# A change to a kernel

A Trainium2 kernel in raw Bass. Each change is traced through the code before it is run; then its result is given, and at the end why.

## The inputs

From the reference program:

~~~python
kernel_name = 'mk_lm_tower_d1_tok_ids768_r4_3c4454'
~~~

The reference program's inputs, by name, type and shape:

~~~text
x: int32 [2, 2048]
L0_tok_color_W: float32 [4, 64]
L0_tok_shape_W: float32 [4, 64]
L0_tok_quantity_W: float32 [4, 64]
L0_tok_special_W: float32 [6, 192]
L0_attn_norm1_w: float32 [192]
L0_attn_in_proj_w: float32 [192, 920]
L0_attn_conv_w: float32 [512, 4]
L0_attn_conv_b: float32 [512]
L0_attn_dt_bias: float32 [24]
L0_attn_A_log: float32 [24]
L0_attn_D: float32 [24]
L0_attn_out_proj_w: float32 [384, 192]
L0_attn_norm2_w: float32 [192]
L0_attn_w_gate: float32 [192, 768]
L0_attn_w_up: float32 [192, 768]
L0_attn_w_down: float32 [768, 192]
L0_ffn_gate_weight: float32 [8, 192]
L0_ffn_gate_bias: float32 [8]
L0_ffn_w1: float32 [8, 128, 192]
L0_ffn_w2: float32 [8, 192, 128]
L0_ffn_w3: float32 [8, 128, 192]
L0_ffn_sw1: float32 [128, 192]
L0_ffn_sw2: float32 [192, 128]
L0_ffn_sw3: float32 [128, 192]
~~~

## The kernel

This version passes the check below. Parts that the changes do not touch are left out, as marked.

~~~python
from contextlib import ExitStack
import concourse.bass as bass
from concourse import mybir
ALU = mybir.AluOpType
ACT = mybir.ActivationFunctionType
AX_X = mybir.AxisListType.X
F32 = mybir.dt.float32
F16 = mybir.dt.float16
BF16 = mybir.dt.bfloat16
I32 = mybir.dt.int32
U32 = mybir.dt.uint32
NB = 2
L = 2048
Q = 128
NC = L // Q
D = 192
DH, DT = 128, D - 128
V = 70
DI = 384
NH, HD = 24, 16
NS = 64
KC = 4
NM = (DI + 2 * NS) // 128
DM = 768
NF = DM // 128
# ... lines 26 to 48 left out
EMB_SCALE = float(D) ** 0.5
PRE_V, FRONT_V, BACK_V = 3, 11, 23
PRE_P, DECAY_P = 1, 7
def later(c):
    return not (isinstance(c, int) and c == 0)
# ... lines 54 to 63 left out
def program(nc, tokens, position, table, weights, norms, conv_w, conv_b, shared_rows, d_skip, w_out, w_down,
            w2, identity, lower_ones, triangle_rows, exponent_rows, pair_rows, spread_rows, out):
    with ExitStack() as ctx:
        def sb(name, shape, dt=F32):
            return ctx.enter_context(nc.sbuf_tensor(name, shape, dt))
        def sem(name):
            return ctx.enter_context(nc.semaphore(name))
# ... lines 71 to 77 left out
        cw_ = sb("cw_", [128, NM, KC])
# ... lines 79 to 85 left out
        aexp = sb("aexp", [128, NH])
        dsk = sb("dsk", [128, KT])
        skip = sb("skip", [128, KT, 128])
        spread16 = sb("spread16", [128, KT, 2, 128], F16)
        wo = sb("wo", [128, DI // 128, D])
        wd = sb("wd", [128, NF, D])
        w2t = sb("w2t", [128, NE + 1, D])
        idf = sb("idf", [128, 128])
        id16 = sb("id16", [128, 128], F16)
        upper = sb("upper", [128, 128])
        triangles = sb("triangles", [128, 2, 128], F16)
# ... lines 97 to 105 stand in the diff
        mv = sb("mv", [128, NB, 2])
        var0 = sb("var0", [128, NB])
        r0 = sb("r0", [128, NB])
        uc = sb("uc", [128, NB, D])
        u_t = sb("u_t", [128, NB, D, 2], F16)
        u_h = sb("u_h", [128, 2, NB * Q], F16)
        u_l = sb("u_l", [128, NB * Q], F16)
        h0 = sb("h0", [128, NB, D])
        xr = sb("xr", [128, NM, NB, KC - 1 + Q])
        warm = sb("warm", [128, 4])
# ... lines 116 to 155 left out
        sg = sb("sg", [128, 4, NB * Q])
        sgf = sb("sgf", [128, 2, NB * Q])
        gt = sb("gt", [128, NF, NB * Q])
# ... lines 159 to 184 left out
        hh = w_raw[:, 0:NHH * NB * Q].rearrange("p (s t) -> p s t", s=NHH)
        NWT = 5
        at = NHH * NB * Q
        wt_out = w_raw[:, at:at + NWT * NB * D].rearrange("p (s b d) -> p s b d", s=NWT, b=NB)
        at += NWT * NB * D
        acc = w_raw[:, at:at + NB * D].rearrange("p (b d) -> p b d", b=NB)
        assert at + NB * D <= COLS
        sums = nc.dram_tensor("sums", (4, 16 * NB * 2 * Q), F16, kind="Internal").ap()
        bank = [ctx.enter_context(nc.psum_tensor(f"bank{i}", [128, 512], F32)) for i in range(8)]
        p_pair = bank[0:2]
# ... lines 195 to 200 stand in the diff
        w_in_hi, w_in_lo, w_rest_hi, w_rest_lo = sem("w_in_hi"), sem("w_in_lo"), sem("w_rest_hi"), sem("w_rest_lo")
        w_last_hi, w_last_lo = sem("w_last_hi"), sem("w_last_lo")
        passed = sem("passed")
        tokens_in, position_in = sem("tokens_in"), sem("position_in")
        row_ready, emb_in, h0_ready, stat_ready, r0_ready = (sem(n) for n in (
            "row_ready", "emb_in", "h0_ready", "stat_ready", "r0_ready"))
        uc_ready, uh_ready, ul_ready, uh_turned, ul_turned, u_hi_ready, u_lo_ready = (sem(n) for n in (
            "uc_ready", "uh_ready", "ul_ready", "uh_turned", "ul_turned", "u_hi_ready", "u_lo_ready"))
        pre_v, front_v, back_v, pre_p, front_p, back_a = (sem(n) for n in (
            "pre_v", "front_v", "back_v", "pre_p", "front_p", "back_a"))
        h0_copied = sem("h0_copied")
        x_done = [sem(f"x_done{i}") for i in range(2)]
        z_done = [sem(f"z_done{i}") for i in range(2)]
        xr_ready = [sem(f"xr_ready{i}") for i in range(2)]
        dx_ready, dn_ready, de_ready, dl_ready, pab_ready = (sem(n) for n in (
            "dx_ready", "dn_ready", "de_ready", "dl_ready", "pab_ready"))
        am_ready = sem("am_ready")
        xa_ready, halo_kept, xs_ready, b_ready = (sem(n) for n in (
            "xa_ready", "halo_kept", "xs_ready", "b_ready"))
# ... lines 220 to 243 left out
        gu_done, sg_ready, gt_ready = sem("gu_done"), sem("sg_ready"), sem("gt_ready")
# ... lines 245 to 253 left out
        p_ex = [p_out[(e + 1) % 2] for e in range(NP + 2)] + [p_pair[1], p_pair[0]]
        p_gu = (p_pair[0], p_pair[1], p_d0, p_d1, p_pair[0], p_pair[1], p_y, p_pair[1], p_pair[0])
        p_gu_a = (p_pair[0], p_pair[1], p_d0, p_d1, p_pair[0], p_pair[1], p_pair[0], p_pair[1], p_pair[0])
        before_a = (None, None, None, None, 0, 1, 4, 5, 6)
        p_gu_b = (p_d0, p_d1, p_y, p_misc, p_d0, p_d1, p_y, p_d0, p_d1)
# ... lines 259 to 270 left out
        def run(eng, ramp, body, finale):
            ramp()
            body(2, 1, 0)
            with eng.Fori(1, NC - 2) as i:
                body(i + 2, i + 1, i)
            finale(NC - 2, NC - 1)
        @block.sync
        def _(sp):
            def load_weights():
                part = slice(0, COL_G)
                sp.dma_start(w_raw[:, part], weights[0:DH, part]).then_inc(in_w, 16)
                sp.dma_start(wt_raw[:, part], weights[DH:DH + 128, part]).then_inc(in_w, 16)
                sp.dma_start(nrm[:], norms).then_inc(in_w, 16)
            def load_small():
                small = [(cw_[:], conv_w), (cb_[:], conv_b), (shared[:], shared_rows.partition_broadcast(128)),
                         (dsk[:], d_skip), (spread16[0:64], spread_rows), (triangles[:], triangle_rows), (upper[:], lower_ones)]
                assert len(small) == N_SMALL
                for dst, src in small:
                    sp.dma_start(dst, src).then_inc(in_small, 16)
            def load_rows():
                sp.dma_start(ri[:], exponent_rows).then_inc(in_rows, 16)
                sp.dma_start(lj[64:128], pair_rows).then_inc(in_rows, 16)
            def load_columns(part, done):
                sp.dma_start(w_raw[:, part], weights[0:DH, part]).then_inc(done, 16)
                sp.dma_start(wt_raw[:, part], weights[DH:DH + 128, part]).then_inc(done, 16)
            def load_last():
# ... lines 297 to 307 stand in the diff
                settle(sp)
                sp.dma_start(pos[:], position[bass.ds(c * Q, Q), :]).then_inc(position_in, 16)
            def sums_in_rows(c):
                if not later(c):
                    sp.wait_ge(in_rows, 16 * N_ROWS)
                sp.wait_ge(lj_ready, c + 1)
                settle(sp)
                sp.dma_start(sums.rearrange("g (r n) -> (g r) n", r=16), lj[0:64].rearrange("r b f i -> r (b f i)"))\
                    .then_inc(sums_out, 16)
                sp.wait_ge(sums_out, c * 16 + 16)
                settle(sp)
                if later(c):
                    sp.wait_ge(d_done, c * NR)
                settle(sp)
                sp.dma_start(ri[HF:HF + 4].rearrange("g r b f i -> g (r b f i)"), sums[:, 0:HF * NB * 2 * Q])\
                    .then_inc(ri_in, 16)
            def store(c):
                sp.wait_ge(out_sum, c * ND + ND)
                settle(sp)
                sp.dma_start(out[:, bass.ds(c * Q, Q), :].rearrange("b t d -> t b d"), acc[:]).then_inc(out_written, 16)
            def body(p, f, b):
                if p is not None:
                    load_tokens(p + 1)
                    load_position(p)
                    sums_in_rows(p)
                if b is not None:
                    store(b)
            def finale(a, b):
# ... lines 336 to 351 stand in the diff
            load_small()
            run(sp, ramp, body, finale)
            sp.wait_ge(out_written, 16 * NC)
        @block.gpsimd
        def _(pool):
            pool.memset(mhalf[:], -0.5).then_inc(setup_p, 1)
            def rsqrt(c, ready, src, scale, bias, mid, dst, chain, steps, k, done):
                pool.wait_ge(ready, c + 1)
                settle(pool)
# ... lines 361 to 379 stand in the diff
                if later(c):
                    pool.wait_ge(hm_ready, c)
                pool.wait_ge(h0_ready, c + 1)
                settle(pool)
                pool.tensor_copy(h0[:], h0_next[:]).then_inc(h0_copied, 1)
            def halo(c):
                pool.wait_ge(xa_ready, c + 1)
                settle(pool)
                pool.tensor_copy(xr[:, :, :, 0:KC - 1], xr[:, :, :, Q:Q + KC - 1]).then_inc(halo_kept, 1)
            def weighted_x(c, b):
# ... lines 390 to 394 left out
                pool.tensor_tensor(xw[:, b].rearrange("p (g o d) -> p g o d", o=2, d=HD), blocks,
                                   wend[:, b, :].rearrange("p (g o) -> p g o", o=2).unsqueeze(3)
                                   .to_broadcast([128, NH // 2, 2, HD]), ALU.mult).then_inc(xw_ready[b], 1)
            def decayed(c, b):
# ... lines 399 to 403 left out
                pool.tensor_tensor(sv_, sv_, eend[:, b, :].unsqueeze(2).to_broadcast([128, NH, HD]), ALU.mult)\
                    .then_inc(s_decayed[b], 1)
            def gate(c, b):
# ... lines 407 to 409 left out
                pool.tensor_tensor(y[:, b], y[:, b], zs[:, :, b, :], ALU.mult).then_inc(y_ready[b], 1)
# ... lines 411 to 417 left out
            def steps_decay(c):
# ... lines 419 to 426 left out
                pool.tensor_tensor(ap_[:], dt_[:], aexp[:].unsqueeze(1).to_broadcast([128, NB, NH]), ALU.mult).then_inc(decay_p, 1)
# ... lines 428 to 458 left out
            def finale(a, b):
# ... lines 460 to 463 left out
                keep(b)
                gate(b, 0)
                norm2(a)
                gate(b, 1)
                mixed(b)
                experts(a, None)
                norm2(b)
                experts(b, None)
            def norm2(b):
                rsqrt(b, stat2_ready, mv2[:, :, 1], 1.0, 1e-5, var2[:], r2[:], front_p, 1, 1, r2_ready)
            def last_weights(hi, raw):
                x = slice(COL_E, COLS)
                pool.wait_ge(in_experts, 32)
# ... lines 477 to 482 stand in the diff
                pool.memset(xd[:], 0.0).then_inc(setup_p, 1)
# ... lines 484 to 492 stand in the diff
                halo(0)
                weighted_x(0, 0)
                weighted_x(0, 1)
                decayed(0, 0)
                steps_decay(1)
                gate(0, 0)
                decayed(0, 1)
                gate(0, 1)
                halo(1)
                last_weights(w_hi, w_raw)
                last_weights(wt_hi, wt_raw)
            def body(p, f, b):
# ... lines 505 to 508 left out
                if f is not None:
                    pool.wait_ge(vl_turned, b + 1)
                    decayed(f, 0)
                    keep(f)
                    gate(f, 0)
                if p is not None:
                    pre(p)
                    embed(p + 1)
                norm2(b)
                if f is not None:
                    pool.wait_ge(xnt_done, b + 1)
                    decayed(f, 1)
                    gate(f, 1)
                if p is not None:
                    steps_decay(p)
                experts(b, p)
            run(pool, ramp, body, finale)
            pool.wait_ge(emb_in, 32 * (NC + 1))
        @block.scalar
        def _(act):
            act.wait_ge(in_first, 16)
            act.copy(id16[:], idf[:]).then_inc(setup_a, 1)
            act.wait_ge(in_w, 48)
            act.activation(w_hi[:, 0:COL_G], w_raw[:, 0:COL_G], ACT.Copy, scale=nrm[:, 0:1]).then_inc(w_in_hi, 1)
            act.activation(wt_hi[:, 0:COL_G], wt_raw[:, 0:COL_G], ACT.Copy, scale=nrm[:, 1:2]).then_inc(w_in_hi, 1)
            act.wait_ge(in_small, 16 * N_SMALL)
            act.activation(aexp[:], alog, ACT.Exp).then_inc(setup_a, 1)
            def split(c, done, src, hi, taken, head, tail):
                act.wait_ge(done, c + 1)
                if later(c):
                    act.wait_ge(taken[0], c * taken[1])
                act.copy(hi[:, 0, :], src[:, 0:NB * Q]).then_inc(head, 1)
# ... lines 541 to 549 left out
            def convolved_in(c, i, src=p_d):
# ... lines 551 to 554 left out
                act.copy(xr[:, 2 * i:2 * i + 2, :, KC - 1:KC - 1 + Q],
                         src[i][:].rearrange("p (m b t) -> p m b t", m=2, b=NB)).then_inc(xr_ready[i], 1)
            def first_tap(c, i):
# ... lines 558 to 561 left out
                for m in (2 * i, 2 * i + 1):
                    ins = act.activation(xa[:, m], xr[:, m, :, 0:Q], ACT.Identity, bias=cb_[:, m:m + 1],
                                         scale=cw_[:, m, 0:1])
                ins.then_inc(tap_ready[i], 1)
            def gates(c, i, src=(p_y, p_misc)):
# ... lines 567 to 570 left out
                act.activation(zs[:, t], src[i][:, 0:(t.stop - t.start) * NB * Q]
                               .rearrange("p (k b t) -> p k b t", b=NB, t=Q), ACT.Silu).then_inc(zs_ready[i], 1)
            def convolved_first(c):
                act.wait_ge(front_v, c * FRONT_V + 2 * (KC - 1))
# ... lines 575 to 577 left out
                act.activation(xs[:, 0:2], xa[:, 0:2], ACT.Silu).then_inc(xs_first, 1)
            def convolved_rest(c):
# ... lines 580 to 585 left out
                act.activation(xs[:, 2:NM], xa[:, 2:NM], ACT.Silu).then_inc(xs_ready, 1)
                act.activation(bc[NS:128], xa[0:NS, KT], ACT.Silu).then_inc(b_ready, 1)
# ... lines 588 to 606 left out
            def operands(c, src=p_misc):
# ... lines 608 to 614 left out
            def decays(c, src=p_misc):
# ... lines 616 to 646 left out
            def mixed(c, src=p_out[0]):
# ... lines 648 to 654 left out
                        .then_inc(back_a, 1)
                act.wait_ge(back_a, c * 2 + 2)
                act.activation(vv[:], ss[:], ACT.Copy, scale=1.0 / D, bias=1e-6).then_inc(vv_ready, 1)
            def mixed_norm(c, src=p_out[0]):
                act.wait_ge(rm_ready, c + 1)
                if later(c):
                    act.wait_ge(vl_turned, c)
                for b in range(NB):
                    ins = act.activation(v_t[:, b, :, 0], src[:, b * D:(b + 1) * D], ACT.Copy, scale=rm[:, b:b + 1])
                ins.then_inc(vh_ready, 1)
# ... lines 665 to 676 stand in the diff
                        pre_split(p)
            def route(c, src=p_out[0]):
                act.wait_ge(router_done, c + 1)
                if later(c):
                    act.wait_ge(cw_ready, c)
                act.activation(th[:], src[:, 0:NB * NE].rearrange("p (b e) -> p b e", b=NB), ACT.Tanh, scale=0.5)\
                    .then_inc(th_ready, 1)
            def pre_high(c):
                act.wait_ge(uc_ready, c + 1)
                act.wait_ge(r0_ready, c + 1)
# ... lines 687 to 691 left out
            def pre_split(c, src=p_misc):
                high_in(c, uh_turned, src, u_h, (z_done[0], 1), u_hi_ready)
# ... lines 694 to 707 left out
            def expert_gate(c, e, src):
# ... lines 709 to 711 left out
                elif e < 2:
                    act.wait_ge(gt_ready, c * NF + NF - 1 + e)
                elif later(c):
                    act.wait_ge(hh_ready, c * NX)
                act.activation(sg[:, e % 4, :], src[e][:, 0:NB * Q], ACT.Silu).then_inc(sx_ready, 1)
# ... lines 717 to 739 left out
            def finale(a, b):
# ... lines 741 to 743 left out
                act.activation(warm[:, 0:1], mhalf[:, 0:1], ACT.Silu)
# ... lines 745 to 747 left out
                act.activation(warm[:, 0:1], mhalf[:, 0:1], ACT.Silu)
                def mlp_gate(f):
                    act.wait_ge(gu_done, b * NF + f + 1)
                    if f >= 2:
                        act.wait_ge(gt_ready, b * NF + f - 1)
                    act.activation(sgf[:, f % 2, :], p_d[f % 2][:, 0:NB * Q], ACT.Silu).then_inc(sg_ready, 1)
# ... lines 754 to 756 left out
                mixed(b, p_misc)
                expert_gate(a, 2, p_gu_a)
                mixed_norm(b, p_misc)
# ... lines 760 to 762 left out
                high_in(b, vh_turned, p_y, v_h, (gu_done, NF), v_hi_ready)
# ... lines 764 to 770 left out
                for f in range(2, NF):
# ... lines 772 to 776 left out
                route(b, p_misc)
# ... lines 778 to 781 left out
            def split_v(b):
                high_in(b, vh_turned, p_out[1], v_h, (gu_done, NF), v_hi_ready)
            def split_x(b):
                split(b, xnt_done, p_out[1], x_h, (h13_done, NX), x_hi_ready, x_hi_tail)
            def ramp():
                pre_high(0)
                pre_split(0)
# ... lines 789 to 795 left out
                pre_split(1, p_out[1])
                gates(0, 1)
                gates(0, 0)
                operands(0, p_pair[1])
                convolved_first(0)
                convolved_rest(0)
                convolved_in(1, 0, p_out)
                act.wait_ge(setup_p, SETUP_P)
                act.activation(warm[:, 1:2], mhalf[:, 0:1], ACT.Exp)
                b_on_tokens(0)
                to_ends(0, p_pair[1])
# ... lines 807 to 811 left out
                convolved_in(1, 1, p_out)
# ... lines 813 to 819 left out
                operands(1, p_out[0])
                act.activation(warm[:, 2:3], mhalf[:, 0:1], ACT.Silu)
                convolved_first(1)
                convolved_rest(1)
                gates(1, 1, p_pair)
                gates(1, 0, p_pair)
                act.activation(warm[:, 3:4], mhalf[:, 0:1], ACT.Exp)
                b_on_tokens(1)
                decays(1, p_out[0])
            def body(p, f, b):
# ... lines 830 to 837 left out
                act.activation(warm[:, 0:1], mhalf[:, 0:1], ACT.Silu)
# ... lines 839 to 844 left out
                act.activation(warm[:, 0:1], mhalf[:, 0:1], ACT.Silu)
# ... lines 846 to 848 left out
        def _(ve):
# ... lines 850 to 860 left out
            def setup_first():
                ve.wait_ge(in_w, 48)
                ve.wait_ge(w_in_hi, 1)
                ve.scalar_tensor_tensor(w_lo[:, 0:COL_G], w_raw[:, 0:COL_G], nrm[:, 0:1], w_hi[:, 0:COL_G],
                                        ALU.mult, ALU.subtract).then_inc(w_in_lo, 1)
            def setup_second():
                ve.wait_ge(w_in_hi, 2)
                ve.scalar_tensor_tensor(wt_lo[:, 0:COL_G], wt_raw[:, 0:COL_G], nrm[:, 1:2], wt_hi[:, 0:COL_G],
                                        ALU.mult, ALU.subtract).then_inc(w_in_lo, 1)
            def middle_weights(wt):
# ... lines 871 to 873 left out
                ve.scalar_tensor_tensor(lo[:, m], raw[:, m], scale, hi[:, m], ALU.mult, ALU.subtract).then_inc(w_rest_lo, 1)
# ... lines 875 to 881 left out
                ve.wait_ge(head, c + 1)
                ve.wait_ge(tail, c + 1)
                ve.tensor_tensor(lo[:], src[:, 0:NB * Q], hi[:, 0, :], ALU.subtract).then_inc(lo_ready, 1)
                ve.tensor_tensor(hi[0:DT, 1, :], src[DT:128, NB * Q:2 * NB * Q], hi[DT:128, 1, :], ALU.subtract)\
                    .then_inc(lo_tail, 1)
            def low_parts(c, src, scale, parts, ready):
                for b in range(NB):
                    ins = ve.scalar_tensor_tensor(parts[:, b, :, 1], src[b], scale[:, b:b + 1], parts[:, b, :, 0],
                                                  ALU.mult, ALU.subtract)
                ins.then_inc(ready, 1)
# ... lines 892 to 903 stand in the diff
                if later(c):
                    ve.wait_ge(uh_ready, c)
                    ve.wait_ge(ul_ready, c)
                pre_steps.start()
                ve.bn_stats(stat[:, 0, :], h0_next[:, 0, :]).then_inc(pre_v, 1)
                ve.bn_stats(stat[:, 1, :], h0_next[:, 1, :]).then_inc(pre_v, 1)
                pre_steps.next(c)
                ve.wait_ge(pre_v, pre_steps.next(c))
                settle(ve)
                ve.bn_aggr(mv[:, 0, :], stat[:, 0, :]).then_inc(pre_v, 1)
                pre_steps.next(c)
                assert pre_steps.n == PRE_V
                settle(ve)
                ve.bn_aggr(mv[:, 1, :], stat[:, 1, :]).then_inc(stat_ready, 1)
                ve.wait_ge(stat_ready, c + 1)
                for b in range(NB):
                    ins = ve.tensor_scalar(uc[:, b, :], h0_next[:, b, :], mv[:, b, 0:1], None, ALU.subtract)
                ins.then_inc(uc_ready, 1)
            def pre_low(c):
                ve.wait_ge(uc_ready, c + 1)
# ... lines 924 to 930 stand in the diff
                    front_steps.start()
                if k == 1:
                    ve.wait_ge(tap_ready[m // 2], c + 1)
                else:
                    ve.wait_ge(front_v, front_steps.reached(c))
                last = m == NM - 1 and k == KC - 1
                ve.scalar_tensor_tensor(xa[:, m], xr[:, m, :, k:k + Q], cw_[:, m, k:k + 1], xa[:, m], ALU.mult, ALU.add)\
                    .then_inc(xa_ready if last else front_v, 1)
                if not last:
                    front_steps.next(c)
                else:
                    assert front_steps.n == FRONT_V, front_steps.n
            def taps(c, m):
                for k in range(1, KC):
                    convolve_tap(c, m, k)
            def steps_dt(c, src=p_out[1]):
# ... lines 947 to 949 left out
                ve.tensor_tensor(dx[:], src[:, 0:NB * NH].rearrange("p (b h) -> p b h", b=NB),
                                 dtb.unsqueeze(1).to_broadcast([128, NB, NH]), ALU.add).then_inc(dx_ready, 1)
                ve.wait_ge(dx_ready, c + 1)
                ve.scalar_tensor_tensor(dn[:], dx[:], -1.0, dx[:], ALU.mult, ALU.min).then_inc(dn_ready, 1)
                ve.tensor_scalar(am_[:], dx[:], 0.0, None, ALU.max).then_inc(am_ready, 1)
            def masked_g(c):
                ve.wait_ge(bt_ready, c + 1)
                ve.tensor_tensor(gm[:], p_y[:, 0:NB * Q].rearrange("p (b i) -> p b i", b=NB),
                                 upper[:].unsqueeze(1).to_broadcast([128, NB, Q]), ALU.mult).then_inc(gm_ready, 1)
            def operands(c, src=p_misc):
# ... lines 960 to 967 left out
            def scaled_x(c, b):
# ... lines 969 to 974 left out
                ve.tensor_tensor(blocks, p_d[b][:, 0:DI].rearrange("p (g o d) -> p g o d", o=2, d=HD),
                                 dt_[:, b, :].rearrange("p (g o) -> p g o", o=2).unsqueeze(3)
                                 .to_broadcast([128, NH // 2, 2, HD]), ALU.mult).then_inc(xd_ready[b], 1)
            def masks(c, units):
                for r in units:
# ... lines 980 to 984 left out
                    ve.scalar_tensor_tensor(mr[:, r % NMR], er[:, r % NER], 1.0,
                                            gm[:, r // NQ, :].unsqueeze(1).to_broadcast([128, HG, Q]), ALU.min, ALU.mult)\
                        .then_inc(m_ready, 1)
            def from_state(c, b):
# ... lines 989 to 993 left out
                ve.tensor_tensor(t1[:, b], p_misc[:, 0:DI].rearrange("p (k i) -> p k i", k=KT), ecx[:, :, b, :],
                                 ALU.mult).then_inc(t1_ready[b], 1)
# ... lines 996 to 1002 left out
            def new_state(c, b):
                ve.wait_ge(sn_done[b], c + 1)
                ve.wait_ge(s_decayed[b], c + 1)
                ve.tensor_tensor(state[NS:128, b, :], state[NS:128, b, :], p_misc[NS:128, 0:DI], ALU.add).then_inc(s_ready[b], 1)
            def mixed(c, src=p_out[0]):
                ve.wait_ge(vh_ready, c + 1)
                ve.wait_ge(h0_copied, c + 1)
                if later(c):
                    ve.wait_ge(h1_ready, c)
                ve.tensor_tensor(hm[:], src[:, 0:NB * D].rearrange("p (b d) -> p b d", b=NB), h0[:], ALU.add)\
                    .then_inc(hm_ready, 1)
            def swiglu(c, p, f):
                for t in range(NF):
                    if p is not None and t == NF - 1:
                        pre_split(p)
                    ve.wait_ge(sg_ready, c * NF + t + 1)
# ... lines 1019 to 1025 stand in the diff
                    if f is not None and t in (0, 3):
                        masks(f, (6 + t // 3,))
                    if p is not None:
                        if t == 1:
                            pre_add(p)
                            pre_stats(p)
                    if not later(c) and t in (0, 2, 3, 5):
                        last_weights(*divmod((0, 2, 3, 5).index(t), 2))
            def second_input(c, src=p_out[0]):
                back_steps.start()
                ve.wait_ge(mlp_done, c + 1)
# ... lines 1037 to 1051 left out
            def norm2(c, src=p_out[0]):
                second_input(c, src)
                norm2_stats(c)
            def norm2_apply(c):
# ... lines 1056 to 1058 left out
                for b in range(NB):
                    ve.tensor_scalar(xn[:, b, :], h1[:, b, :], mv2[:, b, 0:1], r2[:, b:b + 1], ALU.subtract, ALU.mult)\
                        .then_inc(xn_ready[b], 1)
            def ranks(c, s, n, before, gt_, ge_, p, m, hidden_of, src):
                other = s.unsqueeze(2).to_broadcast([128, NB, n, n])
                own = s.unsqueeze(3).to_broadcast([128, NB, n, n])
                prior = before.unsqueeze(1).to_broadcast([128, NB, n, n])
# ... lines 1066 to 1070 left out
                ve.tensor_tensor(ge_[:], ge_[:], prior, ALU.mult).then_inc(back_v, 1)
# ... lines 1072 to 1083 left out
            def route_scores(c):
                ve.wait_ge(th_ready, c + 1)
                ve.tensor_scalar(sc[:], th[:], 0.5, 0.5, ALU.mult, ALU.add).then_inc(back_v, 1)
                ve.wait_ge(back_v, back_steps.next(c))
                ve.tensor_tensor(sv[:], sc[:], gbias.unsqueeze(1).to_broadcast([128, NB, NE]), ALU.add).then_inc(back_v, 1)
# ... lines 1089 to 1092 left out
            def route_groups(c, p, src):
# ... lines 1094 to 1096 left out
                ve.tensor_scalar(g_on[:], g_rank[:].unsqueeze(3).to_broadcast([128, NB, NG, GE]), 1.5, None,
# ... lines 1098 to 1101 left out
            def route_weights(c, src):
                on = g_on[:].rearrange("p b g j -> p b (g j)")
                ve.tensor_tensor(e_gt[:], e_gt[:], on.unsqueeze(2).to_broadcast([128, NB, NE, NE]), ALU.mult).then_inc(back_v, 1)
                ve.tensor_tensor(g_sc[:], on, sc[:], ALU.mult).then_inc(back_v, 1)
# ... lines 1106 to 1110 left out
                ve.scalar_tensor_tensor(e_w[:], e_rank[:], 1.5, g_sc[:], ALU.is_lt, ALU.mult).then_inc(back_v, 1)
# ... lines 1112 to 1121 left out
                ve.tensor_tensor(cw[:], e_w[:], e_inv[:].unsqueeze(2).to_broadcast([128, NB, NE]), ALU.mult)\
                    .then_inc(cw_ready, 1)
                assert back_steps.n == BACK_V, back_steps.n
            def hidden(c, e, src=p_gu):
# ... lines 1126 to 1131 left out
                ve.tensor_tensor(hh[:, e % NHH, :], sg[:, e % 4, :], src[e][:, NB * Q:2 * NB * Q], ALU.mult)\
# ... lines 1133 to 1158 left out
            def finale(a, b):
# ... lines 1160 to 1175 left out
                def mlp_gated(f):
                    ve.wait_ge(sg_ready, b * NF + f + 1)
                    if f == 0:
                        ve.wait_ge(mlp_done, b)
                    ve.tensor_tensor(gt[:, f, :], sgf[:, f % 2, :], p_d[f % 2][:, NB * Q:2 * NB * Q], ALU.mult)\
                        .then_inc(gt_ready, 1)
# ... lines 1182 to 1185 left out
                v_low(b, p_misc)
                route_weights(a, p_gu_a)
                hidden(a, 4, p_gu_a)
                mixed(b, p_misc)
                low_in(b, vl_turned, p_d0[:, 0:NB * Q], v_l, v_lo_ready)
                hidden(a, 5, p_gu_a)
                for f in range(NF):
                    mlp_gated(f)
                weighed_sum(a, NP)
                norm2(b, p_misc)
# ... lines 1196 to 1210 left out
            def weighed_sum(c, e):
# ... lines 1212 to 1216 left out
                for b in range(NB):
                    ins = ve.scalar_tensor_tensor(acc[:, b], p_ex[e][:, b * D:(b + 1) * D], cw[:, b, e - 1:e],
                                                  acc[:, b], ALU.mult, ALU.add)
                ins.then_inc(out_sum, 1)
            def v_low(c, src=p_out[0]):
                ve.wait_ge(vh_ready, c + 1)
                low_parts(c, (src[:, 0:D], src[:, D:2 * D]), rm, v_t, vl_ready)
            def split_v(b):
                low_in(b, vl_turned, p_pair[1][:, 0:NB * Q], v_l, v_lo_ready)
            def split_x(b):
                split(b, x_hi_ready, x_hi_tail, p_out[1], x_h, x_l, x_lo_ready, x_lo_tail)
            def ramp():
                setup_table()
                pre_add(0)
                pre_stats(0)
                setup_first()
# ... lines 1233 to 1239 stand in the diff
                taps(0, 0)
                pre_low(1)
                taps(0, 1)
                taps(0, 2)
                pre_split(1, p_pair[0][:, NB * Q:2 * NB * Q])
                taps(0, 3)
                operands(0, p_pair[1])
                steps_dt(1, p_pair[0])
                scaled_x(0, 0)
                scaled_x(0, 1)
                masked_g(0)
                masks(0, range(4))
                from_state(0, 0)
                taps(1, 0)
                masks(0, (4, 5))
                taps(1, 1)
                new_state(0, 0)
                scanned(0, 0)
                masks(0, (6, 7))
# ... lines 1259 to 1262 left out
                operands(1, p_out[0])
# ... lines 1264 to 1301 left out
        def _(pe):
# ... lines 1303 to 1309 left out
            def turn(c, dst, low, parts, high_ready, low_ready, high_turned, low_turned, between=lambda: None):
                pe.wait_ge(high_ready, c + 1)
                for b in range(NB):
                    pe.matmul(dst[:, b * Q:(b + 1) * Q], parts[:, b, 0:DH, 0], id16[:], start=True, stop=True)
                between()
                pe.wait_ge(low_ready, c + 1)
                for b in range(NB):
                    ins = pe.matmul(dst[:, (NB + b) * Q:(NB + b + 1) * Q], parts[:, b, DH:D, :].rearrange("p c s -> p (c s)"), id16[:],
                                    start=True, stop=True)
                ins.then_inc(high_turned, 1)
# ... lines 1320 to 1326 stand in the diff
                elif dst is p_misc:
                    pe.wait_ge(s_ready[0], c)
                turn(c, dst, low, u_t, uh_ready, ul_ready, uh_turned, ul_turned)
            def project_dt(c, dst=p_out[1]):
                if not later(c):
                    pe.wait_ge(w_in_hi, 2)
                    pe.wait_ge(w_in_lo, 2)
                pe.wait_ge(u_hi_ready, c + 1)
                pe.wait_ge(u_lo_ready, c + 1)
                if later(c):
                    pe.wait_ge(dx_ready, c)
                settle(pe)
                for i in range(NB):
                    ins = split_products(dst[:, i * NH:(i + 1) * NH], slice(DI, ZD), u_h, u_l,
                                         slice(i * Q, (i + 1) * Q), False)
                ins.then_inc(dt_done, 1)
            def project_in_x(c, dst, tiles, f=None):
# ... lines 1344 to 1347 left out
                if later(c):
                    if dst is p_out:
                        pe.wait_ge(h0_ready, c + 1)
                settle(pe)
                for t in tiles:
                    i, j = divmod(t, 2)
                    col = COL_X + t * 128
                    ins = split_products(dst[i][:, j * NB * Q:(j + 1) * NB * Q], slice(col, col + 128),
# ... lines 1356 to 1358 left out
            def project_in_z(c, dst=(p_y, p_misc)):
                if later(c):
                    if dst is p_pair:
# ... lines 1362 to 1368 left out
                for k in (2, 0, 1):
                    ins = split_products(dst[k // 2][:, k % 2 * NB * Q:(k % 2 + 1) * NB * Q],
# ... lines 1371 to 1396 left out
            def running_sums(c, dst=p_misc):
                if not later(c):
                    pe.wait_ge(in_small, 16 * N_SMALL)
                    pe.wait_ge(setup_p, SETUP_P)
                pe.wait_ge(pab_ready, c + 1)
                if dst is p_misc:
# ... lines 1403 to 1406 left out
                for b in range(NB):
                    for i, part in enumerate((pa, pb)):
                        pe.matmul(dst[:, b * Q:(b + 1) * Q], part[:, b].rearrange("p f r -> p (f r)"), upper16[:],
                                  start=(i == 0), stop=(i == 1))
                o = dst[:, 256:256 + NB * NH]
# ... lines 1412 to 1414 left out
                o = dst[:, 256 + NB * NH:256 + 2 * NB * NH]
# ... lines 1416 to 1444 left out
            def masked(c, units):
                for r in units:
# ... lines 1447 to 1449 left out
                    for h in UNITS[q]:
                        row = h * HD % 128 // 32 * 32
                        k = h * HD // 128
                        ins = pe.matmul(p_y[row:row + 32, k * Q:(k + 1) * Q], xd[:, b, h, :],
# ... lines 1454 to 1523 left out
            def state_read(c, b, p):
# ... lines 1525 to 1531 left out
                for k in range(KT):
                    ins = pe.matmul(p_misc[:, k * Q:(k + 1) * Q], state[:, b, k * 128:(k + 1) * 128], xs[:, KT, b, :],
                                    start=True, stop=True)
                ins.then_inc(yi_done[b], 1)
            def state_share(c, b):
# ... lines 1537 to 1539 left out
                pe.matmul(p_misc[:, 0:DI], bt[:, b, :], xw[:, b, :], start=True, stop=True).then_inc(sn_done[b], 1)
            def project_out(c, b, dst=p_out[0]):
                if b == 0 and dst is p_misc:
                    pe.wait_ge(t1_ready[1], c + 1)
                elif b == 0:
# ... lines 1545 to 1549 left out
                for k in range(DI // 128):
                    ins = pe.matmul(dst[:, b * D:(b + 1) * D], y[:, b, k, :], wo[:, k, :],
# ... lines 1552 to 1554 left out
            def turn_v(c, dst=p_out[1], low=p_pair[1][:, 0:NB * Q], between=lambda: None):
                if dst is p_y:
                    pe.wait_ge(y_sum[1], c + 1)
                    pe.wait_ge(hh_ready, (c - 1) * NX + 3)
                elif later(c):
# ... lines 1560 to 1562 left out
                turn(c, dst, low, v_t, vh_ready, vl_ready, vh_turned, vl_turned, between)
# ... lines 1564 to 1566 left out
            def mlp_gate_up(c, f, o):
                split_products(o[:, 0:NB * Q], slice(COL_G + f * 128, COL_G + (f + 1) * 128), v_h, v_l,
                               slice(0, NB * Q), True)
                split_products(o[:, NB * Q:2 * NB * Q], slice(COL_U + f * 128, COL_U + (f + 1) * 128), v_h, v_l,
                               slice(0, NB * Q), True).then_inc(gu_done, 1)
            def mlp_down(c, f, dst):
                pe.wait_ge(gt_ready, c * NF + f + 1)
                if f == 0:
                    pe.wait_ge(hm_ready, c + 1)
                for b in range(NB):
                    ins = pe.matmul(dst[:, b * D:(b + 1) * D], gt[:, f, b * Q:(b + 1) * Q], wd[:, f, :],
                                    start=(f == 0 and b == 0), stop=(f == NF - 1), skip_group_check=True)
                if f == NF - 1:
                    ins.then_inc(mlp_done, 1)
            def swiglu(c, p, f_):
                if not later(c):
                    pe.wait_ge(w_rest_hi, 2)
                    pe.wait_ge(w_rest_lo, 2)
                    pe.wait_ge(zs_ready[0], 2)
# ... lines 1586 to 1601 stand in the diff
                mlp_down(c, NF - 2, p_out[0])
                mlp_down(c, NF - 1, p_out[0])
                if p is not None:
                    project_dt(p)
            def turn_x(c, p, dst=p_out[1]):
                if p is not None:
                    pe.wait_ge(dx_ready, p + 1)
                settle(pe)
                for b in range(NB):
                    pe.wait_ge(xn_ready[b], c + 1)
                    pe.transpose(dst[:, b * Q:(b + 1) * Q], xn[:, b, 0:DH], idf[:])
                    ins = pe.transpose(dst[:, (NB + b) * Q:(NB + b + 1) * Q], xn[:, b, D - 128:D], idf[:])
                ins.then_inc(xnt_done, 1)
            def router(c, dst=p_out[0]):
# ... lines 1616 to 1624 left out
                for b in range(NB):
                    ins = split_products(dst[:, b * NE:(b + 1) * NE], slice(COL_R, COLS), x_h, x_l,
# ... lines 1627 to 1644 left out
            def experts(c, p, f):
# ... lines 1646 to 1648 left out
                def gate_up(e):
                    if e < 2:
                        pe.wait_ge(gt_ready, c * NF + NF - 1 + e)
                    elif e == 6:
                        pe.wait_ge(zs_ready[0], p + 1)
                    elif gu_before[e] is None:
# ... lines 1655 to 1681 left out
            def finale(a, b):
# ... lines 1683 to 1691 left out
                def gate_up(e):
                    if e < 2:
                        pe.wait_ge(gt_ready, a * NF + NF - 1 + e)
                    elif before_a[e] is None:
# ... lines 1696 to 1699 left out
                def mlp(f):
                    if f < 2:
                        pe.wait_ge(hh_ready, a * NX + 3 + f)
                    else:
                        pe.wait_ge(gt_ready, b * NF + f - 1)
                    mlp_gate_up(b, f, p_d[f % 2])
# ... lines 1706 to 1708 left out
                project_out(b, 0, p_misc)
                project_out(b, 1, p_misc)
# ... lines 1711 to 1724 left out
                mlp_down(b, 0, p_misc)
                mlp(3)
                mlp_down(b, 1, p_misc)
                mlp(4)
                mlp_down(b, 2, p_misc)
                mlp(5)
                mlp_down(b, 3, p_misc)
                down(a, 5)
                mlp_down(b, 4, p_misc)
                mlp_down(b, 5, p_misc)
# ... lines 1735 to 1741 left out
                def gate_up_last(e):
                    if e < 2:
                        pe.wait_ge(gt_ready, b * NF + NF - 1 + e)
                    elif before_b[e] is not None:
                        pe.wait_ge(hh_ready, b * NX + before_b[e] + 1)
                    elif e == 3:
                        pe.wait_ge(th_ready, b + 1)
                    gate_up_products(e, p_gu_b[e])
                def down_last(e):
                    if e < 2:
                        pe.wait_ge(out_sum, a * ND + 2 - e)
                    elif e >= NP + 2:
                        pe.wait_ge(out_sum, a * ND + e - NP + 1)
                    down(b, e)
                router(b, p_misc)
# ... lines 1757 to 1767 left out
            def ramp():
                pe.wait_ge(in_first, 16)
                pre_turn(0, p_misc, p_pair[1][:, 0:NB * Q])
# ... lines 1771 to 1773 left out
                project_dt(0, p_pair[0])
# ... lines 1775 to 1777 left out
                pre_turn(1, p_out[1], p_pair[0][:, NB * Q:2 * NB * Q])
                running_sums(0, p_pair[1])
                project_dt(1, p_pair[0])
                project_in_x(1, p_out, (0, 1))
                scan_operands(0)
                sums_on_channels(0)
                project_in_x(1, p_out, (2, 3))
# ... lines 1785 to 1789 left out
                project_in_z(1, p_pair)
                second_scan(0, None, lambda: state_share(0, 1), lambda: running_sums(1, p_out[0]))
# ... lines 1792 to 1816 left out
SETUP_P = 7
def kernel(x, L0_tok_color_W, L0_tok_shape_W, L0_tok_quantity_W, L0_tok_special_W, L0_attn_norm1_w,
# ... lines 1819 to 1856 left out
    arrays = {
        "tokens": np.concatenate([np.transpose(x), np.zeros((Q, NB), np.int32)], axis=0), "position": position,
        "table": np.concatenate([features, L0_tok_special_W], axis=0),
# ... lines 1860 to 1862 left out
        "conv_w": np.transpose(np.reshape(L0_attn_conv_w, (NM, 128, KC)), (1, 0, 2)),
# ... lines 1864 to 1867 left out
        "w_down": np.transpose(np.reshape(L0_attn_w_down, (NF, 128, D)), (1, 0, 2)),
# ... lines 1869 to 1881 left out
~~~

## The check

Each version is built for the chip and then run in the instruction-level simulator with its race detector on. The run must end, and the outputs must be finite and agree with the reference within bounds. A version can fail by a data race, a semaphore race, a deadlock, NaN or inf, wrong values, a read of memory that it has not written, or a refusal by the build. The simulator fills memory that was never written with NaN and refuses most reads of bytes that still belong to an earlier tile.

## Change 1, to the kernel above

~~~diff
--- before.py
+++ after.py
@@ -97,9 +97,9 @@
         upper16, after16 = triangles[:, 0], triangles[:, 1]
         ones16 = sb("ones16", [128, 128], F16)
         mhalf = sb("mhalf", [128, 2])
-        tok = sb("tok", [128, NB], I32)
-        row = sb("row", [128, NB], U32)
-        emb = sb("emb", [128, NB, D])
+        tok = sb("tok", [128, 2, NB], I32)
+        row = sb("row", [128, 2, NB], U32)
+        emb = sb("emb", [128, 2, NB, D])
         pos = sb("pos", [128, D])
         h0_next = sb("h0_next", [128, NB, D])
         stat = sb("stat", [128, NB, 6])
@@ -195,6 +195,7 @@
         p_out = bank[2:4]
         p_misc, p_d0, p_d1, p_y = bank[4:8]
         p_d = (p_d0, p_d1)
+        p_mlp = (p_pair[0], p_pair[1], p_out[1])
         in_first, in_small, in_w, in_late = sem("in_first"), sem("in_small"), sem("in_w"), sem("in_late")
         in_rows, in_mid, in_experts = sem("in_rows"), sem("in_mid"), sem("in_experts")
         setup_v, setup_a, setup_p = sem("setup_v"), sem("setup_a"), sem("setup_p")
@@ -297,11 +298,11 @@
                 sp.dma_start(wo[:], w_out).then_inc(in_late, 16)
                 sp.dma_start(wd[:], w_down).then_inc(in_late, 16)
                 sp.dma_start(w2t[:], w2).then_inc(in_late, 16)
-            def load_tokens(c):
-                if later(c):
+            def load_tokens(c, slot=0):
+                if later(c) and slot == 0:
                     sp.wait_ge(row_ready, c)
                 settle(sp)
-                sp.dma_start(tok[:], tokens[bass.ds(c * Q, Q), :]).then_inc(tokens_in, 16)
+                sp.dma_start(tok[:, slot], tokens[bass.ds(c * Q, Q), :]).then_inc(tokens_in, 16)
             def load_position(c):
                 if later(c):
                     sp.wait_ge(h0_ready, c)
@@ -336,16 +337,16 @@
                 store(a)
                 store(b)
             def ramp():
-                load_tokens(1)
                 load_position(1)
-                load_tokens(2)
                 load_rows()
                 load_columns(slice(COL_G, COL_E), in_mid)
+                load_tokens(2)
                 sums_in_rows(0)
                 load_columns(slice(COL_E, COLS), in_experts)
                 load_last()
                 sums_in_rows(1)
             load_tokens(0)
+            load_tokens(1, 1)
             load_position(0)
             sp.dma_start(idf[:], identity).then_inc(in_first, 16)
             load_weights()
@@ -361,19 +362,19 @@
                 pool.tensor_scalar(mid, src, scale, bias, ALU.mult, ALU.add).then_inc(chain, 1)
                 pool.wait_ge(chain, c * steps + k)
                 pool.tensor_tensor(dst, mid, mhalf[:], ALU.pow).then_inc(done, 1)
-            def embed(c):
+            def embed(c, slot=0):
                 pool.wait_ge(tokens_in, c * 16 + 16)
-                if later(c):
+                if later(c) and slot == 0:
                     pool.wait_ge(emb_in, c * 32)
                 settle(pool)
-                pool.tensor_scalar(row[:], tok[:], float(V - 1), 0.0, ALU.min, ALU.max).then_inc(row_ready, 1)
+                pool.tensor_scalar(row[:, slot], tok[:, slot], float(V - 1), 0.0, ALU.min, ALU.max).then_inc(row_ready, 1)
                 pool.wait_ge(row_ready, c + 1)
-                if later(c):
+                if later(c) and slot == 0:
                     pool.wait_ge(h0_ready, c)
                 settle(pool)
                 for b in range(NB):
-                    pool.indirect_dma_start(emb[:, b, :], None, table, bass.IndirectOffsetOnAxis(row[:, b:b + 1], 0))\
-                        .then_inc(emb_in, 16)
+                    pool.indirect_dma_start(emb[:, slot, b, :], None, table,
+                                            bass.IndirectOffsetOnAxis(row[:, slot, b:b + 1], 0)).then_inc(emb_in, 16)
             def pre(c):
                 rsqrt(c, stat_ready, mv[:, :, 1], 1.0 + 1e-6, 1e-11, var0[:], r0[:], pre_p, PRE_P, 1, r0_ready)
             def keep(c):
@@ -477,6 +478,9 @@
                 pool.tensor_copy(hi[:, x], raw[:, x]).then_inc(w_last_hi, 1)
             def ramp():
                 embed(0)
+                embed(1, 1)
+                pre(0)
+                keep(0)
                 pool.memset(state[:], 0.0).then_inc(setup_p, 1)
                 pool.memset(xr[:, :, :, 0:KC - 1], 0.0).then_inc(setup_p, 1)
                 pool.memset(ones16[:], 1.0).then_inc(setup_p, 1)
@@ -484,9 +488,6 @@
                 pool.memset(bc[0:NS], 0.0).then_inc(setup_p, 1)
                 pool.memset(bt[:, :, 0:NS], 0.0).then_inc(setup_p, 1)
                 pool.wait_ge(setup_p, SETUP_P)
-                keep(0)
-                embed(1)
-                pre(0)
                 pre(1)
                 embed(2)
                 steps_decay(0)
@@ -665,12 +666,12 @@
             def swiglu(c, p):
                 for f in range(NF):
                     act.wait_ge(gu_done, c * NF + f + 1)
-                    if f >= 2:
-                        act.wait_ge(gt_ready, c * NF + f - 1)
+                    if f >= 3:
+                        act.wait_ge(gt_ready, c * NF + f - 2)
                     else:
                         if later(c):
                             act.wait_ge(hh_ready, c * NX)
-                    act.activation(sg[:, f % 2, :], p_pair[f % 2][:, 0:NB * Q], ACT.Silu).then_inc(sg_ready, 1)
+                    act.activation(sg[:, f % 3, :], p_mlp[f % 3][:, 0:NB * Q], ACT.Silu).then_inc(sg_ready, 1)
                     if f == 3 and p is not None:
                         pre_high(p)
                     if f == NF - 1 and p is not None:
@@ -892,12 +893,12 @@
             def low_in(c, turned, src, lo, ready):
                 ve.wait_ge(turned, c + 1)
                 ve.tensor_copy(lo[:], src).then_inc(ready, 1)
-            def pre_add(c):
+            def pre_add(c, slot=0):
                 ve.wait_ge(emb_in, c * 32 + 32)
                 ve.wait_ge(position_in, c * 16 + 16)
                 if later(c):
                     ve.wait_ge(h0_copied, c)
-                ve.scalar_tensor_tensor(h0_next[:], emb[:], EMB_SCALE, pos[:].unsqueeze(1).to_broadcast([128, NB, D]),
+                ve.scalar_tensor_tensor(h0_next[:], emb[:, slot], EMB_SCALE, pos[:].unsqueeze(1).to_broadcast([128, NB, D]),
                                         ALU.mult, ALU.add).then_inc(h0_ready, 1)
             def pre_stats(c):
                 ve.wait_ge(h0_ready, c + 1)
@@ -924,7 +925,7 @@
                 ve.wait_ge(r0_ready, c + 1)
                 ve.wait_ge(uh_ready, c + 1)
                 low_parts(c, (uc[:, 0, :], uc[:, 1, :]), r0, u_t, ul_ready)
-            def pre_split(c, src=p_out[1][:, NB * Q:2 * NB * Q]):
+            def pre_split(c, src=p_pair[0][:, NB * Q:2 * NB * Q]):
                 low_in(c, ul_turned, src, u_l, u_lo_ready)
             def convolve_tap(c, m, k):
                 if m == 0 and k == 1:
@@ -1019,7 +1020,7 @@
                     if t == 0:
                         if later(c):
                             ve.wait_ge(mlp_done, c)
-                    ve.tensor_tensor(gt[:, t, :], sg[:, t % 2, :], p_pair[t % 2][:, NB * Q:2 * NB * Q], ALU.mult)\
+                    ve.tensor_tensor(gt[:, t, :], sg[:, t % 3, :], p_mlp[t % 3][:, NB * Q:2 * NB * Q], ALU.mult)\
                         .then_inc(gt_ready, 1)
                     if p is not None and t == 3:
                         pre_low(p)
@@ -1233,7 +1234,7 @@
                 pre_low(0)
                 setup_second()
                 pre_split(0, p_pair[1][:, 0:NB * Q])
-                pre_add(1)
+                pre_add(1, 1)
                 pre_stats(1)
                 ve.wait_ge(in_small, 16 * N_SMALL)
                 steps_dt(0, p_pair[0])
@@ -1320,7 +1321,7 @@
                 for b in range(NB):
                     ins = pe.matmul(low[:, b * Q:(b + 1) * Q], parts[:, b, 0:DH, 1], id16[:], start=True, stop=True)
                 ins.then_inc(low_turned, 1)
-            def pre_turn(c, dst=p_misc, low=p_out[1][:, NB * Q:2 * NB * Q]):
+            def pre_turn(c, dst=p_misc, low=p_pair[0][:, NB * Q:2 * NB * Q]):
                 if not later(c):
                     pe.wait_ge(setup_a, 1)
                     pe.wait_ge(setup_v, SETUP_V)
@@ -1586,16 +1587,17 @@
                     pe.wait_ge(zs_ready[1], 2)
                 split_of_v(c)
                 for f in range(NF):
-                    if f >= 2:
-                        pe.wait_ge(gt_ready, c * NF + f - 1)
+                    if f >= 3:
+                        pe.wait_ge(gt_ready, c * NF + f - 2)
                     else:
                         if later(c):
                             pe.wait_ge(out_sum, c * ND)
-                    mlp_gate_up(c, f, p_pair[f % 2])
+                    mlp_gate_up(c, f, p_mlp[f % 3])
                     if f == 0 and f_ is not None:
                         exponents(f_, 8)
                         exponents(f_, 9)
                     if f == NF - 1 and p is not None:
+                        pe.wait_ge(gt_ready, c * NF + NF - 2)
                         pre_turn(p)
                     if f >= 2:
                         mlp_down(c, f - 2, p_out[0])
~~~

### Trace

1. The hunks, in order:
   - `tok`, `row` and `emb` gain a slot dimension of 2.
   - `p_mlp` names banks 0, 1 and 3.
   - `load_tokens(c, slot)` skips its `row_ready` wait for slot 1.
   - The sync ramp drops `load_tokens(1)` and moves `load_tokens(2)`; `load_tokens(1, 1)` now follows `load_tokens(0)`.
   - `embed(c, slot)` skips its `emb_in` and `h0_ready` waits for slot 1.
   - The Pool ramp issues `embed(1, 1)`, `pre(0)` and `keep(0)` before the memsets.
   - Scalar `swiglu` uses `sg[f % 3]` and `p_mlp[f % 3]`, with a `gt_ready` distance of 3.
   - `pre_add` takes a slot; vector `pre_split` reads bank 0 columns 256:512 by default.
   - Vector `swiglu` follows the three banks; the vector ramp calls `pre_add(1, 1)`.
   - `pre_turn` puts its low half in bank 0; PE `swiglu` follows, with a new `gt_ready` wait before `pre_turn`.

2. Shapes. `tok[:, slot]` is [128, 2] against a token slice of 128 rows by NB = 2. `emb[:, slot, b, :]` is [128, 192], and `row[:, slot, b:b + 1]` is [128, 1]. `sg` has 4 slots, so `f % 3` fits. `emb` grows by 1536 bytes per partition and the small tiles by 16 in all; the full total cannot be formed. The shapes close.

3. Three-bank MLP, first trips. f = 0, 1, 2 write banks 0, 1, 3. f = 3 waits `gt_ready >= 6c + 1`, so `gt[0]`, the last reader of bank 0, is done; f = 4 waits 6c + 2 and f = 5 waits 6c + 3, which free banks 1 and 3. The scalar side uses the same values for `sg` slots 0, 1 and 2. f = 2 also takes the `hh_ready` wait, so old expert use of `sg[2]` is finished.

4. Does f = 2 write bank 3 while the turned v is still read there? `split_v` copies `p_out[1]` into `v_h`, which the f = 0 matmuls already need. The body of `split_of_v` is left out, but any order that makes `v_h` valid at f = 0 covers this later write. Bank 3's other earlier readers include `steps_dt`, covered by `pe.wait_ge(dx_ready, p + 1)` in `turn_x`, and the weighed sums, covered by `out_sum >= c * ND`.

5. Can `project_dt(p)`, default `p_out[1]`, overwrite bank 3 while f = 5 is read? `mlp_down(c, NF - 1, ...)` waits `gt_ready >= 6c + 6` on PE before `project_dt`, and `gt[5]` follows the scalar read through `sg_ready`. This closes.

6. Bank 0 for the low half. `pre_turn(p)` comes after `pe.wait_ge(gt_ready, c * NF + NF - 2)`, which is 6c + 4: `gt[0..3]` done, including f = 3, the last user of bank 0. The vector queue increments that fourth count before `pre_low(p)`, so there is no cycle. The next writer is the first expert gate, which waits only 6c + 5 while `pre_split(p)` runs at t = 5. Could it overwrite unread columns? `project_dt` precedes it on PE and waits `u_lo_ready >= p + 1`, which `pre_split` raises. The ramp calls pass their own banks.

7. Expert use of `sg`. e = 0 needs 6c + 5 and slot 0 was last read by `gt[3]`. e = 1 needs 6c + 6, so slots 1 and 2 are also free for e = 1 and e = 2. No overlap.

8. Pool ramp order. `pre(0)` formerly followed `pool.wait_ge(setup_p, SETUP_P)`, which covered `mhalf`. Is `mhalf` now read too early? Its memset precedes the `row` instruction, and `pool.wait_ge(row_ready, 1)` waits on that later Pool instruction; each core also runs its own partitions in order, as the Trainium skill's GPSIMD page describes. `SETUP_P` still counts 7. `keep(0)` waits `h0_ready >= 1` from `pre_add(0)`, which needs only `emb_in` and position 0. No cycle: `load_position(1)` waits `h0_ready >= 1`, `load_tokens(2)` waits `row_ready >= 2`, and `embed(2)` waits `emb_in >= 64` and `h0_ready >= 2`.

9. Token semaphore. The sync queue now issues `load_tokens(0)` then `load_tokens(1, 1)`. The second has `if later(c) and slot == 0:` false, so no wait stands between them; only `settle(sp)`, whose body is left out, does. Both do `.then_inc(tokens_in, 16)`. Pool's `embed(0)` waits `tokens_in >= 16`. Can the second load supply part of those 16? The old code waited `row_ready >= 1` before load 1, which followed the read of tokens 0. The Trainium skill's DMA page states that completion is not FIFO per issuing engine, that each increment is made up of per-engine +1 writes, and that two in-flight DMAs on one semaphore can pass a wait before the first has landed. So 16 can be reached by a mix, and `tok[:, 0]` read before it is complete.

10. Gather semaphore. `embed(0)` issues two indirect DMAs on `emb_in` (total 32). `embed(1, 1)` skips `pool.wait_ge(emb_in, c * 32)` and the `h0_ready` wait; its `tokens_in >= 32` and `row_ready >= 2` waits say nothing about the first gathers. It issues two more on `emb_in`. The vector engine's `pre_add(0)` waits `emb_in >= 32` with up to four DMAs in flight and a possible total of 64. Any mix reaching 32 lets it through while `emb[:, 0]` may be incomplete. Separate slots protect the bytes from being overwritten, not the meaning of the count.

11. Do other waits hide this? `pre_add(0)` has only `emb_in` and `position_in` before reading `emb[:, 0]`. Elsewhere the printed code waits for totals (`in_w` 48, `in_experts` 32) or serialises the loads, so these two intermediate thresholds are new. The later `load_tokens(2)` waits `row_ready >= 2`, so the overlap is limited to the first two chunks.

12. Weighing. The bank and `sg` rotation closes on its `gt_ready` and `u_lo_ready` waits. The faults are the two intermediate waits, `tokens_in >= 16` first and `emb_in >= 32` next, each reachable by increments of different unordered DMAs. The forecast is a semaphore race, met at `tokens_in`. What remains uncertain is the left-out `settle` and whether the detector takes same-queue DMAs as ordered.

Verdict before the run: it fails with a semaphore race (chance of passing: 27 in 100).

### Result

The version failed with a semaphore race.

~~~text
SemaphoreRace: Pool (I-184) waits for semaphore $117 tokens_in >= 16, which can be met by SP (I-53) (incremented it to 16) and also by SP (I-55) (incremented it to 32): on hardware the wait may pass after either.
~~~

## Trying a fix

Step 9 found this fault: I-53 and I-55 are the loads of chunks 0 and 1, and `embed(0)` is the wait for 16. Step 10's `emb_in >= 32` is the same slip. Each second transfer must start after the first count is full; the slots can stay.

~~~diff
--- before.py
+++ after.py
@@ -300,5 +300,7 @@
                 sp.dma_start(w2t[:], w2).then_inc(in_late, 16)
             def load_tokens(c, slot=0):
-                if later(c) and slot == 0:
+                if slot:
+                    sp.wait_ge(tokens_in, c * 16)
+                elif later(c):
                     sp.wait_ge(row_ready, c)
                 settle(sp)
@@ -347,8 +349,8 @@
                 sums_in_rows(1)
             load_tokens(0)
-            load_tokens(1, 1)
             load_position(0)
             sp.dma_start(idf[:], identity).then_inc(in_first, 16)
             load_weights()
+            load_tokens(1, 1)
             load_small()
             run(sp, ramp, body, finale)
@@ -370,5 +372,7 @@
                 pool.tensor_scalar(row[:, slot], tok[:, slot], float(V - 1), 0.0, ALU.min, ALU.max).then_inc(row_ready, 1)
                 pool.wait_ge(row_ready, c + 1)
-                if later(c) and slot == 0:
+                if slot:
+                    pool.wait_ge(emb_in, c * 32)
+                elif later(c):
                     pool.wait_ge(h0_ready, c)
                 settle(pool)
~~~

Load 1 now follows `tokens_in >= 16`, and the second gathers follow `emb_in >= 32`, so neither can supply part of the earlier count. Totals stay 32 and 64, and no semaphore is added. Load 1 moves behind the weight loads, so its new wait holds none of them back; no cycle appears, as load 0 waits for nothing printed. A fault in the bank rotation or the early `pre(0)` could still have been hidden. Chance of passing: 77 in 100.

The patched version failed with a data race.

~~~text
RaceCondition: Single-core race (core 0)
READ(xr) without proper synchronization with prior op WRITE(xr) which is Pool instruction #17, but this READ is only synchronized with Pool instructions through #14.
Prior Instruction I-216 :  PL Memset out=[dt.float32@xr_set:[[1048, 128], [131, 8], [1, 3]]] mode=Const constant=0  update:S[setup_p]++1
Current Instruction I-645 : ACT Activation wait:S[xr_ready0]>=1 out=[dt.float32@xa_set:[[1024, 128], [1, 256]]] in=[dt.float32@xr_set:[[1048, 128], [131, 2], [1, 128]], dt.float32@cb__set:[[4, 128], [1, 1]], dt.float32@cw__set:[[16, 128], [1, 1]], 0] func=ActivationFunctionType.Identity 
~~~

### A second try, on top of the first

The run shows the first fault gone and another that it hid. I-216 is the third `setup_p` memset, `xr[:, :, :, 0:KC - 1]`; I-645 is `first_tap(0, 0)`, which reads `xr[:, m, :, 0:Q]` and so the zeroed columns. Before the change, `pre(0)` stood behind the memsets, so whatever followed `r0_ready` followed them too. With `pre(0)` and `keep(0)` moved ahead, the state memset lies between `keep(0)` and #17, so #14 is likely the `r0_ready` write. Step 8 checked only `mhalf`. The scalar engine waits for `SETUP_P` in its ramp only after the taps. A direct wait in `first_tap` keeps the early `pre(0)`. The vector taps follow through `tap_ready`; PE has its own wait in `running_sums(0)`.

~~~diff
--- before.py
+++ after.py
@@ -561,4 +561,6 @@
                          src[i][:].rearrange("p (m b t) -> p m b t", m=2, b=NB)).then_inc(xr_ready[i], 1)
             def first_tap(c, i):
+                if not later(c):
+                    act.wait_ge(setup_p, SETUP_P)
                 act.wait_ge(xr_ready[i], c + 1)
                 if later(c):
~~~

The printed memsets give `setup_p` exactly seven increments, so the wait at 7 orders the whole set before the first tap and no later increment can race with it. Pool reaches the memsets through the embeds, `pre(0)` and `keep(0)`, none of which waits in printed code for a tap, so no cycle is seen. What may remain is another tile that leaned on the old order in left-out lines, or a clash in the bank rotation. Chance of passing: 77 in 100.

The patched version passed the check.

The run confirms that no reported fault is left; it was not run on a chip. The `emb_in` hunk was never tested alone. The patch cures both faults, but serialises the two token loads and their gathers, and puts `load_small()` behind chunk 0's tokens. "must start after the first count is full" is too strong: a semaphore per slot would also do. The calls of `first_tap` stand in left-out lines, but the second message shows that the scalar ramp's `SETUP_P` wait does not cover I-645.

## Why change 1 failed

Two rules decide the runs. First, a wait below the combined total of two DMAs on one semaphore is safe only if the second DMA's increments are ordered after that wait, or after the increments that it counted. This comes from the checker's rule and agrees with the Trainium skill's DMA page, by which two DMAs in flight can fill such a wait between them. Before the change, `row_ready >= 1` held the second token load behind that wait.

Second, an increment cannot cover an instruction that its engine issues after it. The first count of `r0_ready` carried the Pool ramp's memsets to other engines only while `pre(0)` stood behind them. Once `pre(0)` moved ahead, a reader of memset bytes needed another ordered path to the memset, such as a wait on `setup_p`.

A chip would be exposed to the first fault too. The same page reports stale data seen on trn2 in this pattern; here `tok[:, 0]` could be read before it is complete. That harm was not run.

The trace in hindsight. The forecast was right, and step 9 decided it.

The first result settles step 12's doubt: neither `settle` nor the shared queue orders the loads for the checker. The fault of step 10 was not reached by that run; the patched version orders the gathers, so no run shows it alone.

Step 12 is wrong to count the two intermediate waits as all the faults. Step 8 prepared the miss: of the memsets it tests only `mhalf`, although `pre(0)` used to follow `pool.wait_ge(setup_p, SETUP_P)`, so `r0_ready` also ordered the others. The second run showed that losing this order is a data race on `xr`.

Step 4 leaned on the left-out `split_of_v`. The patched version passed with the bank rotation unchanged, so the check reports nothing against steps 3 to 7.

To carry over. When a prefetch drops the wait between two DMAs that raise one semaphore, check every wait below their combined total: a second buffer slot protects the bytes from being overwritten, but the count needs its own semaphore, a restored order or a wait for the combined total. When an instruction moves ahead of others on its queue, check who relied on its semaphore to cover them.
